# A change to a kernel

A Trainium2 kernel in Tile. Each change is traced through the code before it is run; then its result is given, and at the end why.

## The reference

~~~python
import numpy as np
import jax
import jax.numpy as jnp
def _softmax(x, axis=-1):
    return jax.nn.softmax(x, axis=axis)
def _gelu(x):
    return jax.nn.gelu(x, approximate=True)
def _silu(x):
    return jax.nn.silu(x)
def _sigmoid(x):
    return jax.nn.sigmoid(x)
def _layernorm(x, axis=-1, eps=1e-05):
    m = jnp.mean(x, axis=axis, keepdims=True)
    v = jnp.var(x, axis=axis, keepdims=True)
    return (x - m) / jnp.sqrt(v + eps)
def _scatter_add(tgt, idx, src, axis=0):
    return tgt.at[idx].add(src)
def _segment_sum(src, seg, n):
    return jax.ops.segment_sum(src, seg, n)
kernel_name = 'mk_seq_postln_d1_jaxref_r4_0c7530'
def setup_inputs(seed: int=0):
    np.random.seed(seed)
    _w = jnp.asarray
    def _L0_attn_setup():
        import jax, jax.numpy as jnp
        import numpy as np
        B, T, D = (1, 1024, 256)
        H, KD, VD = (16, 64, 64)
        MIN_THETA, MAX_THETA = (1.0, 10000.0)
        def _sin_cos(t, d, dtype):
            half = d // 2
            p = jnp.arange(half, dtype=dtype) / (half - 1)
            thetas = MIN_THETA * (MAX_THETA / MIN_THETA) ** p
            pos = jnp.arange(t, dtype=dtype)[:, None] / thetas[None, :]
            return (jnp.sin(pos), jnp.cos(pos))
        def _rope(x, sin, cos):
            d = x.shape[-1] // 2
            x_hi, x_lo = (x[..., :d], x[..., d:])
            y_lo = x_lo * cos + x_hi * sin
            y_hi = x_hi * cos - x_lo * sin
            return jnp.concatenate([y_lo, y_hi], axis=-1)
        key = jax.random.key(seed)
        k0, k1, k2 = jax.random.split(key, 3)
        x = jax.random.normal(k0, (B, T, D), dtype=jnp.float32)
        W_in = jax.random.normal(k1, ((2 * KD + VD) * H, D), dtype=jnp.float32) * 0.02
        b_in = jnp.zeros(((2 * KD + VD) * H,), dtype=jnp.float32)
        W_out = jax.random.normal(k2, (D, H * VD), dtype=jnp.float32) * 0.02
        b_out = jnp.zeros((D,), dtype=jnp.float32)
        return {'x': x, 'W_in': W_in, 'b_in': b_in, 'W_out': W_out, 'b_out': b_out}
    _L0_attn_in = _L0_attn_setup()
    def _L0_ffn_setup():
        import jax, jax.numpy as jnp
        import numpy as np
        N_EXPERTS = 16
        TOP_K = int(N_EXPERTS * 0.2)
        EPS = 1e-12
        key = jax.random.key(seed)
        ks = jax.random.split(key, 6)
        B, T, D, H, E = (4, 256, 256, 512, N_EXPERTS)
        x = jax.random.normal(ks[0], (B, T, D), dtype=jnp.float32)
        gate = jax.random.normal(ks[1], (D, E), dtype=jnp.float32)
        W1 = jax.random.normal(ks[2], (E, D, H), dtype=jnp.float32) * (1.0 / np.sqrt(D))
        b1 = jax.random.normal(ks[3], (E, H), dtype=jnp.float32) * 0.02
        W2 = jax.random.normal(ks[4], (E, H, D), dtype=jnp.float32) * (1.0 / np.sqrt(H))
        b2 = jax.random.normal(ks[5], (E, D), dtype=jnp.float32) * 0.02
        return {'x': x, 'gate': gate, 'W1': W1, 'b1': b1, 'W2': W2, 'b2': b2}
    _L0_ffn_in = _L0_ffn_setup()
    _d = {'L0_attn_x': _L0_attn_in['x'], 'L0_attn_W_in': _L0_attn_in['W_in'], 'L0_attn_b_in': _L0_attn_in['b_in'], 'L0_attn_W_out': _L0_attn_in['W_out'], 'L0_attn_b_out': _L0_attn_in['b_out'], 'L0_ffn_gate': _L0_ffn_in['gate'], 'L0_ffn_W1': _L0_ffn_in['W1'], 'L0_ffn_b1': _L0_ffn_in['b1'], 'L0_ffn_W2': _L0_ffn_in['W2'], 'L0_ffn_b2': _L0_ffn_in['b2']}
    _x0 = _d['L0_attn_x']
    _d['L0_attn_x'] = jax.random.normal(jax.random.fold_in(jax.random.key(seed), 1), (4, 1024, 256), dtype=_x0.dtype)
    del _x0
    return _d
def reference(L0_attn_x, L0_attn_W_in, L0_attn_b_in, L0_attn_W_out, L0_attn_b_out, L0_ffn_gate, L0_ffn_W1, L0_ffn_b1, L0_ffn_W2, L0_ffn_b2):
    def _L0_attn_ref(x, W_in, b_in, W_out, b_out):
        import jax, jax.numpy as jnp
        import numpy as np
        B, T, D = (1, 1024, 256)
        H, KD, VD = (16, 64, 64)
        MIN_THETA, MAX_THETA = (1.0, 10000.0)
        def _sin_cos(t, d, dtype):
            half = d // 2
            p = jnp.arange(half, dtype=dtype) / (half - 1)
            thetas = MIN_THETA * (MAX_THETA / MIN_THETA) ** p
            pos = jnp.arange(t, dtype=dtype)[:, None] / thetas[None, :]
            return (jnp.sin(pos), jnp.cos(pos))
        def _rope(x, sin, cos):
            d = x.shape[-1] // 2
            x_hi, x_lo = (x[..., :d], x[..., d:])
            y_lo = x_lo * cos + x_hi * sin
            y_hi = x_hi * cos - x_lo * sin
            return jnp.concatenate([y_lo, y_hi], axis=-1)
        b, t, _ = x.shape
        proj = x @ W_in.T + b_in
        i1, i2 = (KD * H, 2 * KD * H)
        q = proj[..., :i1].reshape(b, t, H, KD).transpose(0, 2, 1, 3)
        k = proj[..., i1:i2].reshape(b, t, H, KD).transpose(0, 2, 1, 3)
        v = proj[..., i2:].reshape(b, t, H, VD).transpose(0, 2, 1, 3)
        sin, cos = _sin_cos(t, KD, x.dtype)
        q = _rope(q, sin, cos)
        k = _rope(k, sin, cos)
        scale = 1.0 / np.sqrt(KD)
        att = jnp.einsum('bhqd,bhkd->bhqk', q, k) * jnp.asarray(scale, x.dtype)
        mask = jnp.tril(jnp.ones((t, t), dtype=bool))
        att = jnp.where(mask[None, None], att, jnp.asarray(-jnp.inf, x.dtype))
        att = jax.nn.softmax(att, axis=-1)
        y = jnp.einsum('bhqk,bhkd->bhqd', att, v)
        y = y.transpose(0, 2, 1, 3).reshape(b, t, H * VD)
        return y @ W_out.T + b_out
    def _L0_ffn_ref(x, gate, W1, b1, W2, b2):
        import jax, jax.numpy as jnp
        import numpy as np
        N_EXPERTS = 16
        TOP_K = int(N_EXPERTS * 0.2)
        EPS = 1e-12
        raw_gate = jax.nn.softmax(jnp.einsum('btd,de->bte', x, gate), axis=-1)
        _, topk_idx = jax.lax.top_k(raw_gate, TOP_K)
        mask = jax.nn.one_hot(topk_idx, raw_gate.shape[-1], dtype=raw_gate.dtype).sum(axis=2)
        gate_topk = mask * raw_gate
        gate_topk = gate_topk / jnp.maximum(jnp.sum(jnp.abs(gate_topk), axis=-1, keepdims=True), EPS)
        hidden = jax.nn.relu(jnp.einsum('btd,edh->bteh', x, W1) + b1)
        expert_out = jnp.einsum('bteh,ehd->bted', hidden, W2) + b2
        return jnp.einsum('bte,bted->btd', gate_topk, expert_out)
    x = L0_attn_x
    x = _layernorm(x + _L0_attn_ref(x, L0_attn_W_in, L0_attn_b_in, L0_attn_W_out, L0_attn_b_out), axis=-1)
    x = _layernorm(x + _L0_ffn_ref(x, L0_ffn_gate, L0_ffn_W1, L0_ffn_b1, L0_ffn_W2, L0_ffn_b2), axis=-1)
    return x
_drawn_inputs = setup_inputs
def setup_inputs(seed=0):
    import zlib
    import numpy as np
    out = dict(_drawn_inputs(seed))
    spreads = {'L0_attn_b_in': (0.0, 0.1), 'L0_attn_b_out': (0.0, 0.1)}
    factors = {'L0_ffn_b1': 5.124, 'L0_ffn_b2': 3.541}
    for name, (base, spread) in spreads.items():
        noise = np.random.default_rng([zlib.crc32(name.encode()), seed]).standard_normal(out[name].shape)
        drawn = base * np.exp(spread * noise) if base else spread * noise
        out[name] = jnp.asarray(drawn.astype(out[name].dtype))
    for name, factor in factors.items():
        out[name] = (out[name] * factor).astype(out[name].dtype)
    return out
~~~

## The kernel

This version passes the check below. Parts that the changes do not touch are left out, as marked.

~~~python
from contextlib import ExitStack
import numpy as np
import concourse.bass as bass
import concourse.tile as tile
from concourse import mybir
from concourse._compat import with_exitstack
from concourse.bass import ds, ts
from concourse.masks import make_causal_mask, make_identity
FP = mybir.dt.float32
I32 = mybir.dt.int32
AF = mybir.ActivationFunctionType
ALU = mybir.AluOpType
AX = mybir.AxisListType
PSUM = bass.MemoryType.PSUM
NO_SYNC = mybir.DependencyInfo(mybir.DependencyClass.NoSync, mybir.DependencyReason.DATA)
P = 128
B, T, D = 4, 1024, 256
H, KD = 16, 64
NP = H // 2
HF = H * KD
DC = D // P
TC = T // P
NG = T // 512
NT = B * T
E, TOPK, FF = 16, 3, 512
FC = FF // P
NTC = NT // P
NTB = NT // 512
LN_EPS = 1e-5
GATE_EPS = 1e-12
BIG = 1e30
S_BITS = 8
# ... lines 33 to 39 stand in the diff
NHUSUAL = E // 2
NUSUAL = NL1 + NL2 + NHUSUAL
W2_AT = DC * FF
B1_AT = W2_AT + FC * D
B2_AT = B1_AT + FC
WROW = B2_AT + D
SCALE = -0.125
def layernorm(nc, pool, acc, c0, n, eps_t):
# ... lines 48 to 54 stand in the diff
    nc.scalar.activation(std, mv[:, :, 1], AF.Sqrt, bias=eps_t)
    rstd = pool.tile([P, n], FP, tag=f"ln_rstd{n}")
# ... lines 57 to 67 stand in the diff
    with ExitStack() as ctx:
        def pool(name, bufs, **kw):
            return ctx.enter_context(tc.tile_pool(name=name, bufs=bufs, **kw))
        xp = pool("a_x", 3)
        wp = pool("a_w", 2)
        rp = pool("a_rope", 1)
# ... lines 74 to 82 left out
        ps_s = pool("ps_s", 4, space=PSUM)
        ps_y = pool("ps_y", 4, space=PSUM)
        xT_v = xT.rearrange("b (c p) t -> b p c t", p=P)
        x_v = x.rearrange("b (c p) d -> b p c d", p=P)
        late = tc.keep_in_program_order
        xts, accs = {}, {}
        def load_x(b, g):
# ... lines 90 to 97 stand in the diff
            return nc.sync.dma_start(out=wqk[n], in_=w_qk[n % NP])
        def load_v(n):
            wv[n] = wp.tile([P, DC, 2 * P], FP, tag="wv", name="wv")
            return nc.sync.dma_start(out=wv[n], in_=w_v[n % NP // 2])
        def load_o(n):
            wo[n] = wop.tile([P, D], FP, tag="wo", name="wo")
            return nc.sync.dma_start(out=wo[n], in_=w_outT[ts(n % NP, P)])
# ... lines 105 to 119 left out
        bo = cp.tile([P, D], FP, tag="bo")
        def load_rest():
            late(nc.sync.dma_start(out=bv, in_=b_v))
            late(nc.sync.dma_start(out=bo, in_=b_out.partition_broadcast(P)))
# ... lines 124 to 144 stand in the diff
                in_=zero.unsqueeze(1).to_broadcast([P, T * D // (P * 512), 512]),
            ))
        rot = {}
        raws, swps = {}, {}
        def project(n, i, g, kind=None):
            b, p = divmod(n, NP)
            if i == 0:
                half = rot[n, 0, g] = qkp.tile([P, 512], FP, tag=f"rotq{g}", name="rotq")
                part = raw = qkp.tile([P, 512], FP, tag="rawq", name="rawq")
                whole = True
            else:
                whole = (n, 1) in rot
# ... lines 157 to 160 left out
                part = raw[:, ts(g, 512)]
            ps = ps_s.tile([P, 512], FP, tag="s", name="pp")
# ... lines 163 to 205 left out
                vds[n // 2] = v_d.tile([NG, 2, 32, 2, 4, 2 * P], FP, tag="v_d", name="v_d")
# ... lines 207 to 263 left out
        order = {}
        def after(i, kind):
            tc.add_manual_dep(i.ins, order[kind].ins.name, NO_SYNC, reason="issue order")
# ... lines 267 to 277 left out
        def turn(n, i, hh, h, kind):
            if n not in turned:
                turned[n] = (
                    tp.tile([P, 2, 4, 29, 32], FP, tag="first", name="t_first"),
                    tp.tile([P, 2, 4, 13, 32], FP, tag="last", name="t_last"),
                )
            n_j = min(4, i + 1 - 4 * h)
            order["turn"] = router.on_dve = after(nc.vector.transpose(
                turned[n][h][:, hh, :, ds(i - 4 * h, n_j, step=7 - 4 * h), :],
                probs[n, i, hh][:, ds(512 * h, n_j * P)].rearrange("p (j u q) -> p u j q", u=4, q=32),
            ), kind)
        st = {}
# ... lines 290 to 307 left out
        def close(n):
# ... lines 309 to 315 left out
            st[n] = yT.rearrange("p i a q -> p (i a q)")
        def out(n, h):
            ps = ps_s.tile([P, 2, D], FP, tag="s", name="oo")
            for v in range(2):
                nc.tensor.matmul(
# ... lines 321 to 327 stand in the diff
        for i, g in ((1, 0), (1, 1), (0, 1), (0, 0)):
            project(0, i, g)
        rotate(0, 1)
        rotate(0, 0, 1)
# ... lines 332 to 338 stand in the diff
        with tc.manual_schedule(engines={mybir.EngineType.PE}):
            for n in range(n_pairs + 2):
                b, p = divmod(n, NP)
                if n == 2:
                    load_router()
# ... lines 344 to 349 stand in the diff
                        ends = scores(n, chunks[k])
                    m, kk = divmod(n * n_slots + k - 2, n_slots)
                    rows = [(qc, h) for h in (1, 0) for qc in chunks[kk] if qc >= 4 * h]
                    def turns(last):
                        qc, h = rows.pop(0)
                        for hh in range(2 if one_of(m) else 0):
                            turn(m, qc, hh, h, last)
                            last = "turn"
                        return last
                    if k == 2:
                        last = turns(last)
                    if k in (2, 5) and ahead:
                        project(n + 1, 0, int(k == 2), last)
                        last = "part"
# ... lines 364 to 402 left out
                        values(m, 2 * (n % 2) + k - 3)
                    if k in (1, 2) and n == 0:
                        values(0, k - 1)
# ... lines 406 to 415 stand in the diff
                            b - 1, accs[b - 1], ps_s, "s", ps_s, "s"
                        )
# ... lines 418 to 444 stand in the diff
        nc = self.nc
        def const(name, shape, pool=self.kp):
            a = self.given[name]
            t = pool.tile(shape, FP, tag=name, name=name)
# ... lines 449 to 459 stand in the diff
        self.gate_sb = self.kp.tile([P, DC, E], FP, tag="gate", name="gate_sb")
        late(nc.sync.dma_start(
            out=self.gate_sb, in_=self.given["gate"].rearrange("(c p) e -> p c e", p=P)
        ))
        c["ones"] = self.kp.tile([P, P], FP, tag="ones", name="ones")
        nc.vector.memset(c["ones"], 1.0)
        c["base_blk"] = self.kp.tile([P, E], FP, tag="base_blk", name="base_blk")
        nc.vector.tensor_scalar_mul(c["base_blk"], c["base"], 1.0 / S)
        self.at = self.kp.tile([P, E], FP, tag="at", name="at")
# ... lines 469 to 482 stand in the diff
        lg = rp.tile(full, FP, tag="lg", name="lg")
        st = {}
        def bc(t):
            return t.unsqueeze(2).to_broadcast(full)
        def turn(tb):
            t = rp.tile([P, DC, 512], FP, tag="x2T", name="x2T")
            for c in range(DC):
                ps = ps_t.tile([P, 512], FP, tag=t_tag, name="x2_ps")
                for u in range(4):
                    nc.tensor.transpose(ps[:, ts(u, P)], acc[:, tb * 4 + u, ts(c, P)], self.ident)
                if c % 2:
                    nc.vector.tensor_copy(t[:, c, :], ps)
                else:
                    nc.scalar.copy(t[:, c, :], ps)
            st["x2T"] = t
        def logits(tb):
            ps = ps_p.tile([P, 4, E], FP, tag=p_tag, name="lg_ps")
# ... lines 500 to 508 left out
        def choose():
# ... lines 510 to 518 left out
            gr = rp.tile([P, TOPK, TC], FP, tag="gr", name="gr")
            tmp = rp.tile(full, FP, tag="tmp", name="tmp")
            picks = rp.tile(full, FP, tag="picks", name="picks")
            hots = []
            rank_b = self.consts["rank"].unsqueeze(1).to_broadcast(full)
            for r in range(TOPK):
                hot = rp.tile(full, FP, tag=f"hot{r}", name=f"hot{r}")
# ... lines 526 to 533 stand in the diff
                    nc.vector.tensor_tensor(picks, picks, hot, ALU.add)
                if r < TOPK - 1:
                    nc.vector.scalar_tensor_tensor(lg, hot, -3e38, lg, ALU.mult, ALU.add)
                nc.vector.tensor_tensor(tmp, hot, pr, ALU.mult)
                nc.vector.tensor_reduce(gr[:, r, :], tmp, AX.X, ALU.add)
                hots.append(hot)
            nc.vector.tensor_tensor(s, gr[:, 0, :], gr[:, 1, :], ALU.add)
# ... lines 541 to 555 stand in the diff
                nc.tensor.matmul(
                    ps[:, i, :, :], lhsT=self.consts[k], rhs=st["picks"], start=True, stop=True
                )
            tot = rp.tile([P, E, TC], FP, tag="tot", name="tot")
            nc.vector.tensor_copy(tot, ps[:, 1, :, :].rearrange("p c e -> p e c"))
            slot = rp.tile(full, FP, tag="slot", name="slot")
            nc.vector.tensor_copy(slot, ps[:, 0, :, :])
# ... lines 563 to 573 left out
            nc.vector.tensor_tensor(self.at, upto[:, :, TC - 1], shift, ALU.add)
            nc.vector.tensor_tensor(slot, slot, tot.rearrange("p e c -> p c e"), ALU.add)
            slots = rp.tile([P, TOPK, TC], I32, tag="slots", name="slots")
            for r in range(TOPK):
                nc.vector.tensor_tensor(st["tmp"], st["hots"][r], slot, ALU.mult)
                nc.vector.tensor_reduce(st["m"], st["tmp"], AX.X, ALU.add)
                nc.vector.tensor_copy(slots[:, r, :], st["m"])
# ... lines 581 to 600 stand in the diff
        return cnt
    def blocks(self, cnt, tag, bits=S_BITS):
        nc = self.nc
        i = self.rp.tile([P, E], I32, tag="int", name="int")
# ... lines 605 to 612 left out
    def upto(self, n, tag):
        nc, g = self.nc, n.shape[1]
        incl = self.kp.tile([P, g], FP, tag=tag + "i", name=tag + "i")
        nc.vector.tensor_tensor_scan(incl, n, self.zeros[:, :g], 0.0, ALU.add, ALU.add)
        excl = self.kp.tile([P, g], FP, tag=tag + "e", name=tag + "e")
        nc.vector.tensor_tensor(excl, incl, n, ALU.subtract)
        return incl, excl
# ... lines 620 to 626 stand in the diff
        nc.vector.tensor_tensor(rise[:, : g - 1], step[:, 1:], step[:, : g - 1], ALU.subtract)
# ... lines 628 to 655 stand in the diff
        nc.vector.tensor_scalar_min(et, et, float(g - 1))
        if g > E:
            over = rp.tile([P, NL2], FP, tag="over", name="over")[:, :n_tiles]
            nc.vector.tensor_scalar(over, et, float(E), -float(E), ALU.is_ge, ALU.mult)
# ... lines 660 to 681 stand in the diff
        self.nc.vector.tensor_scalar_max(out, out, 0.0)
        self.nc.vector.tensor_tensor(out, out, n, ALU.min)
        return out
    def first_list(self):
        full = self.blocks(self.count(), "full")
        incl, excl = self.upto(full, "f")
        out = self.tiles(0, NL1, self.consts["base_blk"], incl, excl, S)
        self.done = self.taken(excl, full, NL1, "done")
        return out
    def second_lists(self):
        nc, kp = self.nc, self.kp
        cnt = self.count()
        nc.vector.tensor_scalar_add(cnt, cnt, float(P - 1))
        n = kp.tile([P, 2 * E], FP, tag="items", name="items")
        start = kp.tile([P, 2 * E], FP, tag="start", name="start")
        whole, odd = n[:, :E], n[:, E:]
        half = self.blocks(cnt, "rest", S_BITS - 1)
        pairs = self.blocks(cnt, "pairs")
        nc.vector.scalar_tensor_tensor(odd, pairs, -2.0, half, ALU.mult, ALU.add)
        nc.vector.tensor_tensor(whole, pairs, self.done, ALU.subtract)
        nc.vector.tensor_tensor(start[:, :E], self.consts["base_blk"], self.done, ALU.add)
        nc.vector.tensor_tensor(start[:, E:], self.consts["base_blk"], pairs, ALU.add)
        incl, excl = self.upto(n, "r")
        wide = self.tiles(1, NL2, start, incl, excl, S)
        done = self.taken(excl, n, NL2, "gone")
        nc.vector.tensor_tensor(start, start, done, ALU.add)
        nc.vector.tensor_scalar_mul(start, start, float(SH))
        nc.vector.tensor_tensor(n, n, done, ALU.subtract)
        nc.vector.tensor_scalar_mul(whole, whole, float(SH))
        incl, excl = self.upto(n, "s")
# ... lines 712 to 725 stand in the diff
        yp = pool("m_y", 8)
        op = pool("m_out", NTC // 4)
# ... lines 728 to 731 left out
        ps_r = pool("ps_r", 1, space=PSUM)
        wall_v = wall.rearrange("(e p) r -> e p r", p=P)
        st = {}
        lists = [first, None, None]
        order = [(0, i) for i in range(NL1)]
# ... lines 737 to 741 left out
        def of(t):
            k, i = order[t]
            return lists[k], i
        def halves(t):
            return 1 if order[t][0] == 2 else SH
        def sums_of(t):
# ... lines 748 to 770 stand in the diff
                for h in range(nh):
# ... lines 772 to 780 stand in the diff
            for f0 in range(0, FC, per):
                ps = ps_h.tile([P, per, n], FP, tag="h")
                for f in range(f0, f0 + per):
                    for c in range(DC):
                        nc.tensor.matmul(
                            ps[:, f - f0, :], lhsT=w[:, ds(c * FF + f * P, P)], rhs=xg[:, c, :n],
                            start=(c == 0), stop=(c == DC - 1),
                        )
                for f in range(f0, f0 + per):
                    nc.scalar.activation(
                        hid[:, f, :n], ps[:, f - f0, :], AF.Relu, bias=w[:, ds(B1_AT + f, 1)]
# ... lines 792 to 799 stand in the diff
                for f in range(FC):
                    nc.tensor.matmul(
                        ps[:, h, :], lhsT=hid[:, f, ts(h, P)], rhs=w[:, ds(W2_AT + f * D, D)],
                        start=(f == 0), stop=(f == FC - 1),
                    )
            y = yp.tile([P, SH, D], FP, tag="y")
            nc.vector.tensor_tensor(
                y[:, :nh], ps[:, :nh],
                w[:, ds(B2_AT, D)].unsqueeze(1).to_broadcast([P, nh, D]), ALU.add,
            )
# ... lines 810 to 820 stand in the diff
                    tc.declare_no_dep(
# ... lines 822 to 842 stand in the diff
        res = [op.tile([P, 4, D], FP, tag="r", name="res") for _ in range(n_k)]
        def first_sums():
            for k, r in enumerate(res):
# ... lines 846 to 863 stand in the diff
                        expert_out(t - 1)
                    hidden(t)
                    for go in side.get(t, []):
                        go()
                    if t0 < t < t1 - 1:
# ... lines 869 to 876 left out
        def statistics(k):
# ... lines 878 to 881 left out
            stats = sp.tile([P, 4, 6], FP, tag="o_stats", name="o_stats")
# ... lines 883 to 891 left out
        def scale(k):
            r, rstd, mv = res[k], rstds[k], mvs[k]
# ... lines 894 to 902 left out
        with tc.manual_schedule(engines={mybir.EngineType.DVE, mybir.EngineType.Activation}):
# ... lines 904 to 906 left out
                    scale(k - 1)
            scale(n_k - 1)
# ... lines 909 to 915 stand in the diff
    ap_ = ctx.enter_context(tc.tile_pool(name="acc", bufs=2))
    ident = cp.tile([P, P], FP, tag="ident")
    make_identity(nc, ident)
    eps_t = cp.tile([P, 1], FP, tag="eps")
    nc.vector.memset(eps_t, LN_EPS)
# ... lines 921 to 941 stand in the diff
    thetas = np.float32(1.0) * np.float32(10000.0) ** p
    pos = np.arange(T, dtype=np.float32)[:, None] / thetas[None, :]
    sin, cos = np.sin(pos).T, np.cos(pos).T
    return (
        np.ascontiguousarray(np.concatenate([cos] * 4), dtype=np.float32),
        np.ascontiguousarray(np.concatenate([sin, -sin] * 2), dtype=np.float32),
    )
def expert_rows(w1, b1, w2, b2):
    rows = [
# ... lines 951 to 955 left out
    return np.concatenate(rows, axis=2).reshape(E * P, WROW)
def kernel(**inputs):
# ... lines 958 to 963 left out
    given = {
# ... lines 965 to 968 left out
        "b_qk": b_in[: 2 * HF].reshape(2, NP, P).transpose(2, 0, 1),
        "b_v": b_in[2 * HF :].reshape(NP, P).T,
        "w_outT": i["L0_attn_W_out"].T,
        "b_out": i["L0_attn_b_out"],
        "cos": cos_t,
        "sin": sin_t,
# ... lines 975 to 984 stand in the diff
    nc = bacc.Bacc("TRN2", target_bir_lowering=False, num_devices=1)
    arrays, args = {}, []
    for name, a in given.items():
        a = np.ascontiguousarray(a)
        arrays[f"in_{name}_dram"] = a
        args.append(
            nc.dram_tensor(f"in_{name}_dram", a.shape, mybir.dt.from_np(a.dtype), kind="ExternalInput").ap()
        )
    args.append(nc.dram_tensor("out_0_dram", (B, T, D), FP, kind="ExternalOutput").ap())
# ... lines 994 to 997 left out
~~~

## The check

Each version is built for the chip and then run in the instruction-level simulator with its race detector on. The run must end, and the outputs must be finite and agree with the reference within bounds. A version can fail by a data race, a semaphore race, a deadlock, NaN or inf, wrong values, a read of memory that it has not written, or a refusal by the build. The simulator fills memory that was never written with NaN and refuses most reads of bytes that still belong to an earlier tile. Tile gives a tile its slot at its first write; tiles of one tag take their slots in the order in which the code first writes them, while other ready work may be reordered; a deadlock over slots is found when the kernel is built. The race detector takes semaphore waits and drains, with what follows from them, as order. Queue order serves between TensorE's matmuls and transposes, except in the row-tile case below; on another engine it does not order a compute instruction's write after an earlier compute instruction's read, whatever the distance. It also counts as data races, when nothing orders them, two engines on one PSUM bank and 32-partition quadrant, reads included; two matmuls from different row tiles of one tiling mode into one bank and quadrant; and two Pool instructions in which different Q7 cores both read or both write the same 16 partitions, the cores being counted from each operand's start partition. A wait on an engine's compute instruction covers its earlier compute instructions. Most reads of SBUF or PSUM bytes last written under another tensor's name are refused, padding included.

## Change 1, to the kernel above

~~~diff
--- before.py
+++ after.py
@@ -33,7 +33,9 @@
 S = 1 << S_BITS
 SH = S // P
 REG = NT // S
-NBLK = E * REG + 1
+NBLK = E * (REG + 1) + 1
+DX = D + 8
+ID, GT, RK = D, D + 2, D + 5
 NL1 = -(-(TOPK * (NT - T) - E * (S - 1)) // S)
 NL2 = TOPK * NT // S - NL1
 NHALF = (TOPK * NT + E * (P - 1)) // P - TOPK * NT // P
@@ -48,7 +50,7 @@
     stats = pool.tile([P, n, 6], FP, tag=f"ln_stats{n}")
     mv = pool.tile([P, n, 2], FP, tag=f"ln_mv{n}")
     for i in range(n):
-        nc.vector.bn_stats(stats[:, i, :], acc[:, c0 + i, :])
+        nc.vector.bn_stats(stats[:, i, :], acc[:, c0 + i, :D])
     for i in range(n):
         nc.vector.bn_aggr(mv[:, i, :], stats[:, i, :])
     std = pool.tile([P, n], FP, tag=f"ln_std{n}")
@@ -57,11 +59,11 @@
     nc.vector.reciprocal(rstd, std)
     for i in range(n):
         nc.vector.tensor_scalar(
-            acc[:, c0 + i, :], acc[:, c0 + i, :], mv[:, i, 0:1], rstd[:, i : i + 1],
+            acc[:, c0 + i, :D], acc[:, c0 + i, :D], mv[:, i, 0:1], rstd[:, i : i + 1],
             ALU.subtract, ALU.mult,
         )
 def attention(
-    tc, ap_, ident, eps_t, zero, router, x_a, x_b, sums, v_d,
+    tc, ap_, ident, eps_t, zero, router, sums, v_d,
     x, xT, w_qk, w_v, b_qk, b_v, w_outT, b_out, cos_t, sin_t,
 ):
     nc = tc.nc
@@ -90,8 +92,8 @@
             xts[b, g] = xp.tile([P, DC, 512], FP, tag="xT", name="xT")
             return nc.sync.dma_start(out=xts[b, g], in_=xT_v[b, :, :, ts(g, 512)])
         def load_acc(b):
-            accs[b] = ap_.tile([P, TC, D], FP, tag="acc", name="acc")
-            late(nc.sync.dma_start(out=accs[b], in_=x_v[b]))
+            accs[b] = ap_.tile([P, TC, DX], FP, tag="acc", name="acc")
+            late(nc.sync.dma_start(out=accs[b][:, :, :D], in_=x_v[b]))
         wqk, wv, wo = {}, {}, {}
         def load_qk(n):
             wqk[n] = wp.tile([P, DC, 2, P], FP, tag="wqk", name="wqk")
@@ -124,21 +126,21 @@
             load_acc(0)
         def load_router():
             router.start(late)
-            for d in (x_b, *sums):
+            for d in sums:
                 late(nc.sync.dma_start(
                     out=d[NT:].rearrange("(p h) d -> p (h d)", p=P), in_=zero
                 ))
         def residual(b, h):
-            a = accs[b][:, ts(h, TC // 2), :]
+            a = accs[b][:, ts(h, TC // 2), :D]
             after(nc.gpsimd.tensor_tensor(
                 a, a, bo.unsqueeze(1).to_broadcast([P, TC // 2, D]), ALU.add,
             ), "divide")
         def normalise(b, small):
             layernorm(nc, small, accs[b], 0, TC, eps_t)
-            for d in ([x_a] if b < B - 1 else []) + [x_b, sums[0]]:
-                nc.sync.dma_start(
-                    out=d[ds(b * T, T)].rearrange("(c p) d -> p c d", p=P), in_=accs[b]
-                )
+            nc.sync.dma_start(
+                out=sums[0][ds(b * T, T)].rearrange("(c p) d -> p c d", p=P),
+                in_=accs[b][:, :, :D],
+            )
             late(nc.sync.dma_start(
                 out=sums[1][ds(b * T, T)].rearrange("(p c) d -> p (c d)", p=P)
                 .rearrange("p (k n) -> p k n", n=512),
@@ -321,7 +323,7 @@
                     ps[:, v, :], lhsT=st[n][:, ts(2 * h + v, P)], rhs=wo[n],
                     start=True, stop=True,
                 )
-            return accs[n // NP][:, ds(2 * h, 2), :], ps
+            return accs[n // NP][:, ds(2 * h, 2), :D], ps
         chunks = [(7,), (6,), (5,), (4,), (3, 2), (1, 0)]
         n_slots = len(chunks)
         n_pairs = B * NP
@@ -332,7 +334,7 @@
         for cc in (2, 3):
             values(0, cc)
         load_rest()
-        plan = {}
+        plan, ahead_plan = {}, {}
         first = []
         def one_of(n):
             return 0 <= n < n_pairs
@@ -344,6 +346,8 @@
                 for k in range(n_slots):
                     here, before, ahead = (one_of(n + i) for i in (0, -1, 1))
                     part, ends, last = None, [], "scores"
+                    for go in ahead_plan.pop((n, k), []):
+                        go()
                     if k == 2 and before:
                         product(n - 1, 1)
                     if here:
@@ -406,10 +410,12 @@
                     if k in (0, 4):
                         if n < 2 and k == 4 * (1 - n):
                             residual(0, n)
-                        if p == NP - 1 and b + 1 < B:
-                            residual(b + 1, k // 4)
+                        if p == 0 and 0 < b < B:
+                            residual(b, k // 4)
                     for go in plan.pop((n, k), []):
                         go()
+                    if k == 2 and p == NP - 1 and b + 1 < B:
+                        load_acc(b + 1)
                     if k == 1 and p == 1 and 0 < b < B:
                         normalise(b - 1, sp)
                         steps, place, scatters = router.batch(
@@ -418,27 +424,26 @@
                         for i, go in enumerate(steps):
                             plan[n + i // 2, (3, 5, 1, 3)[i]] = [go]
                         plan[n + 2, 3] = [place]
-                        for i in range(3):
-                            for slot, c0, c1 in ((0, 0, 2), (1, 2, 4), (5, 4, 8)):
-                                plan[n + 3 + i, slot] = scatters[8 * i + c0 : 8 * i + c1]
+                        at = [(n + 2 + i, i2, 1) for i, i2 in ((0, 4), (0, 5))]
+                        at += [(n + 3 + i // 6, i % 6, 1) for i in range(18)]
+                        at += [(n + 3 + i // 2, 2 * (i % 2), 0) for i in range(4)]
+                        for (m, slot, end), go in zip(sorted(at), scatters):
+                            (plan if end else ahead_plan).setdefault((m, slot), []).append(go)
                         if b == B - 1:
-                            plan[n + 6, 1] = [lambda: first.extend(router.first_list())]
-                            plan[n + 6, 3] = [
-                                lambda: first[1](router.on_dve), lambda: first[2](ps_s, "s")
-                            ]
+                            plan.setdefault((n + 6, 1), []).append(
+                                lambda: first.extend(router.first_list())
+                            )
                 if b + 1 < B:
-                    if p == 3:
-                        load_acc(b + 1)
                     if p == 4:
                         late(load_x(b + 1, 0))
                     if p == 6:
                         late(load_x(b + 1, 1))
-            assert not plan
-        return first[0], accs[B - 1], lambda small: normalise(B - 1, small)
+            assert not plan and not ahead_plan
+        return first, accs[B - 1], lambda small: normalise(B - 1, small)
 class Router:
-    def __init__(self, tc, ctx, ident, given, table):
+    def __init__(self, tc, ctx, ident, given, xs):
         self.tc, self.nc = tc, tc.nc
-        self.ident, self.given, self.table = ident, given, table
+        self.ident, self.given, self.xs = ident, given, xs
         self.kp = ctx.enter_context(tc.tile_pool(name="r_keep", bufs=1))
         self.rp = ctx.enter_context(tc.tile_pool(name="r_tmp", bufs=1))
     def start(self, late):
@@ -449,11 +454,9 @@
             late(nc.sync.dma_start(out=t, in_=a.partition_broadcast(P) if len(a.shape) == 1 else a))
             return t
         c = self.consts = {
-            "dump": const("dump", [P, S], self.rp),
             "rank": const("rank", [P, E]),
             "base": const("base", [P, E]),
             "tile": const("tile", [P, NL2]),
-            "part": const("part", [P, 1]),
             "tok": const("tok", [P, NTC]),
             "tri": const("tri", [P, P]),
         }
@@ -469,14 +472,7 @@
         nc.vector.tensor_copy(self.at, c["base"])
         self.zeros = self.kp.tile([P, E * TC], FP, tag="zeros", name="zeros")
         nc.vector.memset(self.zeros, 0.0)
-        rows = self.rp.tile([P, S, 2], FP, tag="rows", name="blank")
-        nc.vector.memset(rows[:, :, 1], 0.0)
-        nc.vector.tensor_copy(rows[:, :, 0], c["dump"])
-        flat = rows.rearrange("p q j -> p (q j)")
-        blocks = self.table.rearrange("(k q) j -> k (q j)", q=S)
-        for k in range(0, NBLK, P):
-            n = min(P, NBLK - k)
-            late(nc.sync.dma_start(out=blocks[k : k + n], in_=flat[:n]))
+        late(nc.sync.dma_start(out=self.xs[(NBLK - 1) * S :], in_=self.given["pad"]))
     def batch(self, b, acc, ps_t, t_tag, ps_p, p_tag):
         nc, rp, kp, tc = self.nc, self.rp, self.kp, self.tc
         full = [P, TC, E]
@@ -526,8 +522,9 @@
                 nc.vector.tensor_reduce(m, lg, AX.X, ALU.max)
                 nc.vector.tensor_tensor(hot, lg, bc(m), ALU.is_equal)
                 nc.vector.tensor_tensor(hot, hot, rank_b, ALU.mult)
-                nc.vector.tensor_reduce(m, hot, AX.X, ALU.max)
-                nc.vector.tensor_tensor(hot, rank_b, bc(m), ALU.is_equal)
+                best = acc[:, :, RK + r]
+                nc.vector.tensor_reduce(best, hot, AX.X, ALU.max)
+                nc.vector.tensor_tensor(hot, rank_b, bc(best), ALU.is_equal)
                 if r == 0:
                     nc.vector.tensor_copy(picks, hot)
                 else:
@@ -541,15 +538,15 @@
             nc.vector.tensor_tensor(s, s, gr[:, 2, :], ALU.add)
             nc.vector.tensor_scalar_max(s, s, GATE_EPS)
             nc.vector.reciprocal(s, s)
-            pair = rp.tile([P, TOPK, TC, 2], FP, tag="pair", name="pair", bufs=2)
             nc.vector.tensor_tensor(
-                pair[:, :, :, 1], gr, s.unsqueeze(1).to_broadcast([P, TOPK, TC]), ALU.mult
+                acc[:, :, GT : GT + TOPK].rearrange("p c r -> p r c"), gr,
+                s.unsqueeze(1).to_broadcast([P, TOPK, TC]), ALU.mult,
             )
             nc.vector.tensor_copy(
-                pair[:, :, :, 0],
-                self.consts["tok"][:, ts(b, TC)].unsqueeze(1).to_broadcast([P, TOPK, TC]),
-            )
-            st.update(m=m, tmp=tmp, picks=picks, hots=hots, pair=pair)
+                acc[:, :, ID:GT],
+                self.consts["tok"][:, ts(b, TC)].unsqueeze(2).to_broadcast([P, TC, GT - ID]),
+            )
+            st.update(m=m, tmp=tmp, picks=picks, hots=hots)
         def place():
             ps = ps_p.tile([P, 2, TC, E], FP, tag=p_tag, name="cnt_ps")
             for i, k in enumerate(("tri", "ones")):
@@ -581,20 +578,22 @@
             st["slots"] = slots
         def scatter(c, r):
             i = nc.gpsimd.indirect_dma_start(
-                out=self.table,
+                out=self.xs,
                 out_offset=bass.IndirectOffsetOnAxis(ap=st["slots"][:, r, c : c + 1], axis=0),
-                in_=st["pair"][:, r, c, :], in_offset=None,
-            )
-            tc.declare_no_dep(
-                i.ins, group=f"scatter{b}", reason="the entries of two scatters differ"
-            )
-            tc.add_to_no_dep_group(f"scatter{b}", i.ins)
+                in_=acc[:, c, :], in_offset=None,
+            )
+            self.apart(i, f"scatter{b}", "two tokens of an expert have two rows")
             tc.add_manual_dep(
                 i.ins, self.behind.ins.name, NO_SYNC, reason="issue order"
             )
+            if b == B - 1:
+                self.behind = i
         return [
             lambda: turn(0), lambda: logits(0), lambda: turn(1), lambda: logits(1),
         ], place, [lambda c=c, r=r: scatter(c, r) for c in range(TC) for r in range(TOPK)]
+    def apart(self, i, group, reason):
+        self.tc.declare_no_dep(i.ins, group=group, reason=reason)
+        self.tc.add_to_no_dep_group(group, i.ins)
     def count(self):
         cnt = self.rp.tile([P, E], FP, tag="cnt", name="cnt")
         self.nc.vector.tensor_tensor(cnt, self.at, self.consts["base"], ALU.subtract)
@@ -620,7 +619,7 @@
     def tiles(self, k, n_tiles, start, incl, excl, q):
         nc, rp, kp = self.nc, self.rp, self.kp
         g, n_blk = start.shape[1], NBLK * S // q
-        qh = q // P
+        full = [P, n_tiles, g]
         step = rp.tile([P, 2 * E], FP, tag="step", name="step")[:, :g]
         nc.vector.tensor_tensor(step, start, excl, ALU.subtract)
         rise = rp.tile([P, 2 * E], FP, tag="rise", name="rise")[:, :g]
@@ -628,28 +627,11 @@
         nc.vector.tensor_scalar(
             rise[:, g - 1 :], step[:, g - 1 :], -1.0, 4.0 * n_blk, ALU.mult, ALU.add
         )
-        past = rp.tile([P, 2 * E], FP, tag="past", name="past")[:, :g]
-        nc.vector.tensor_scalar(past, incl, self.consts["part"], 1.0, ALU.is_le, ALU.mult)
-        nc.vector.tensor_tensor(past, past, rise, ALU.mult)
-        blk = rp.tile([P, 1], FP, tag="blk", name="blk")
-        nc.vector.tensor_reduce(blk, past, AX.X, ALU.add)
-        nc.vector.tensor_tensor(blk, blk, step[:, 0:1], ALU.add)
-        nc.vector.tensor_tensor(blk, blk, self.consts["part"], ALU.add)
-        nc.vector.tensor_scalar_min(blk, blk, float((NBLK - 1) * S // q))
-        idx = rp.tile([P, 1], I32, tag="idx", name="idx")
-        nc.vector.tensor_copy(idx, blk)
-        np_ = -(-n_tiles // 32) * 32
-        rows = rp.tile([P, q, 2], FP, tag=f"rows{q}" if q < S else "rows", name="rows")
-        i = nc.gpsimd.indirect_dma_start(
-            out=rows[:np_].rearrange("p q j -> p (q j)"), out_offset=None,
-            in_=self.table.rearrange("(k q) j -> k (q j)", q=q),
-            in_offset=bass.IndirectOffsetOnAxis(ap=idx[:np_], axis=0),
-        )
-        self.tc.add_manual_dep(i.ins, self.behind.ins.name, NO_SYNC, reason="issue order")
+        tile_n = self.consts["tile"][:, :n_tiles]
         le = rp.tile([P, NL2, 2 * E], FP, tag="le", name="le")[:, :n_tiles, :g]
         nc.vector.tensor_tensor(
-            le, incl.unsqueeze(1).to_broadcast([P, n_tiles, g]),
-            self.consts["tile"][:, :n_tiles].unsqueeze(2).to_broadcast([P, n_tiles, g]), ALU.is_le,
+            le, incl.unsqueeze(1).to_broadcast(full), tile_n.unsqueeze(2).to_broadcast(full),
+            ALU.is_le,
         )
         et = rp.tile([P, NL2], FP, tag="et", name="et")[:, :n_tiles]
         nc.vector.tensor_reduce(et, le, AX.X, ALU.add)
@@ -660,22 +642,24 @@
             nc.vector.tensor_tensor(et, et, over, ALU.add)
         expert = kp.tile([P, n_tiles], I32, tag=f"expert{k}", name=f"expert{k}")
         nc.vector.tensor_copy(expert, et)
-        plain = rp.tile([P, 2, S], FP, tag="plain", name="plain")[:, :, :q]
-        ids = kp.tile([P, qh, n_tiles], I32, tag=f"ids{k}", name=f"ids{k}")
-        gates = kp.tile([P, qh, n_tiles], FP, tag=f"gates{k}", name=f"gates{k}")
-        def part(behind):
-            i = nc.vector.tensor_copy(plain[:np_], rows[:np_].rearrange("p q j -> p j q"))
-            self.tc.add_manual_dep(i.ins, behind.ins.name, NO_SYNC, reason="issue order")
-        def turn(ps_pool, tag):
-            ps = ps_pool.tile([P, 2, qh, np_], FP, tag=tag, name="ids_ps")
-            for j in range(2):
-                for h in range(qh):
-                    nc.tensor.transpose(
-                        ps[:, j, h, :], plain[:np_, j, ts(h, P)], self.ident[:np_, :np_]
-                    )
-            nc.vector.tensor_copy(ids, ps[:, 0, :, :n_tiles])
-            nc.vector.tensor_copy(gates, ps[:, 1, :, :n_tiles])
-        return (expert, ids, gates), part, turn
+        rank = kp.tile([P, n_tiles], FP, tag=f"rank{k}", name=f"rank{k}")
+        nc.vector.tensor_scalar(rank, et, -1.0, float(E), ALU.mult, ALU.add)
+        nc.vector.tensor_tensor(le, le, rise.unsqueeze(1).to_broadcast(full), ALU.mult)
+        blk = rp.tile([P, NL2], FP, tag="blk", name="blk")[:, :n_tiles]
+        nc.vector.tensor_reduce(blk, le, AX.X, ALU.add)
+        nc.vector.scalar_tensor_tensor(blk, blk, step[:, 0:1], tile_n, ALU.add, ALU.add)
+        nc.vector.tensor_scalar_min(blk, blk, float(n_blk - 1))
+        block = kp.tile([P, n_tiles], I32, tag=f"block{k}", name=f"block{k}")
+        nc.vector.tensor_copy(block, blk)
+        return expert, block, rank
+    def ends(self):
+        i = self.kp.tile([P, E], I32, tag="ends", name="ends")
+        self.nc.vector.tensor_copy(i, self.at)
+        def pad(e):
+            v = self.nc.sync.value_load(i[0:1, e : e + 1], min_val=0, max_val=(NBLK - 1) * S)
+            d = self.nc.sync.dma_start(out=self.xs[ds(v, P)], in_=self.given["pad"][:P])
+            self.apart(d, f"scatter{B - 1}", "the rows behind an expert's last")
+        return [lambda e=e: pad(e) for e in range(E)]
     def taken(self, excl, n, limit, tag):
         out = self.kp.tile([P, n.shape[1]], FP, tag=tag, name=tag)
         self.nc.vector.tensor_scalar(out, excl, -1.0, float(limit), ALU.mult, ALU.add)
@@ -712,14 +696,15 @@
         self.used = kp.tile([P, 1], I32, tag="used", name="used")
         nc.vector.tensor_copy(self.used, incl[:, 2 * E - 1 :])
         return wide, self.tiles(2, NHALF, start, incl, excl, P)
-def moe(tc, router, first, last_norm, acc, ident, eps_t, wall, x_a, x_b, sums, out):
+def moe(tc, router, first, last_norm, acc, ident, eps_t, wall, xs, sums, out):
     nc = tc.nc
     with ExitStack() as ctx:
         def pool(name, bufs, **kw):
             return ctx.enter_context(
                 tc.tile_pool(name=name, bufs=bufs, reuse_waits="tile", **kw)
             )
-        xp = pool("m_x", 8)
+        xp = pool("m_x", 7)
+        gp = pool("m_g", 8)
         wp = pool("m_w", 5)
         xgp = pool("m_xg", 2)
         hp = pool("m_h", 2)
@@ -748,23 +733,31 @@
             return sums[1 if NUSUAL - 6 <= t < NUSUAL else t % 2]
         def behind(i):
             tc.add_manual_dep(i.ins, router.behind.ins.name, NO_SYNC, reason="issue order")
+            router.behind = i
             return i
+        rows_v = {
+            1: xs.rearrange("(k p) d -> k p d", p=P),
+            SH: xs.rearrange("(k p h) d -> k p (h d)", p=P, h=SH),
+        }
         def load(t):
-            (expert, _, _), i = of(t)
+            (expert, block, _), i = of(t)
+            nh = halves(t)
+            x = xp.tile([P, SH, DX], FP, tag="x", name="x")
+            k = nc.sync.value_load(
+                block[0:1, i : i + 1], min_val=0, max_val=NBLK * SH // nh - 1
+            )
+            d = nc.sync.dma_start(
+                out=x[:, :nh].rearrange("p h d -> p (h d)"),
+                in_=rows_v[nh][ds(k, 1)].rearrange("o p r -> (o p) r"),
+            )
+            if t < NL1:
+                router.apart(d, f"scatter{B - 1}", "whole blocks of the earlier batches")
             w = wp.tile([P, WROW], FP, tag="w", name="w")
             e = nc.sync.value_load(expert[0:1, i : i + 1], min_val=0, max_val=E - 1)
             nc.sync.dma_start(out=w, in_=wall_v[ds(e, 1)].rearrange("o p r -> (o p) r"))
-            st[t] += [w]
-        def gather(t):
-            (_, ids, _), i = of(t)
-            x = xp.tile([P, SH, D], FP, tag="x", name="x")
-            for h in range(halves(t)):
-                router.behind = behind(nc.gpsimd.indirect_dma_start(
-                    out=x[:, h, :], out_offset=None, in_=x_a if t < NL1 else x_b,
-                    in_offset=bass.IndirectOffsetOnAxis(ap=ids[:, h, i : i + 1], axis=0),
-                ))
-            st[t] = [x]
+            st[t] = [x, w]
         def turn(t):
+            (_, _, rank), i = of(t)
             x, nh = st[t][0], halves(t)
             ps = ps_t.tile([P, DC, S], FP, tag="t")
             for c in range(DC):
@@ -772,9 +765,21 @@
                     nc.tensor.transpose(ps[:, c, ts(h, P)], x[:, h, ts(c, P)], ident)
             xg = xgp.tile([P, DC, S], FP, tag="xg")
             nc.vector.tensor_copy(xg[:, :, : nh * P], ps[:, :, : nh * P])
-            st[t].append(xg)
+            ids = gp.tile([P, SH], I32, tag="ids", name="ids")
+            nc.vector.tensor_copy(ids[:, :nh], x[:, :nh, ID])
+            mine = gp.tile([P, SH, TOPK], FP, tag="mine", name="mine")
+            nc.vector.tensor_scalar(
+                mine[:, :nh], x[:, :nh, RK : RK + TOPK], rank[:, i : i + 1], 1.0,
+                ALU.is_equal, ALU.mult,
+            )
+            nc.vector.tensor_tensor(
+                mine[:, :nh], mine[:, :nh], x[:, :nh, GT : GT + TOPK], ALU.mult
+            )
+            gates = gp.tile([P, SH], FP, tag="gates", name="gates")
+            nc.vector.tensor_reduce(gates[:, :nh], mine[:, :nh], AX.X, ALU.add)
+            st[t] += [xg, ids, gates]
         def hidden(t):
-            _, w, xg = st[t]
+            _, w, xg, _, _ = st[t]
             n = halves(t) * P
             hid = hp.tile([P, FC, S], FP, tag="hid")
             per = 512 // n
@@ -792,8 +797,7 @@
                     )
             st[t].append(hid)
         def expert_out(t):
-            _, w, _, hid = st.pop(t)
-            (_, ids, gates), i = of(t)
+            _, w, _, ids, gates, hid = st.pop(t)
             nh = halves(t)
             ps = ps_o.tile([P, SH, D], FP, tag="o")
             for h in range(nh):
@@ -810,11 +814,11 @@
             before = None
             for h in range(nh):
                 router.on_dve = nc.vector.tensor_scalar(
-                    y[:, h, :], y[:, h, :], gates[:, h, i : i + 1], 1.0, ALU.mult, ALU.mult
+                    y[:, h, :], y[:, h, :], gates[:, h : h + 1], 1.0, ALU.mult, ALU.mult
                 )
             for h in range(nh):
                 s = behind(nc.gpsimd.indirect_dma_start(
-                    out=sums_of(t), out_offset=bass.IndirectOffsetOnAxis(ap=ids[:, h, i : i + 1], axis=0),
+                    out=sums_of(t), out_offset=bass.IndirectOffsetOnAxis(ap=ids[:, h : h + 1], axis=0),
                     in_=y[:, h, :], in_offset=None, compute_op=ALU.add,
                 ))
                 if before is not None:
@@ -822,21 +826,23 @@
                         s.ins, before.ins, reason="an expert has a token once: other rows"
                     )
                 before = s
+                if spread_rows and t >= 5:
+                    spread_rows.pop(0)()
         steps, place, scatters = router.batch(B - 1, acc, ps_t, "t", ps_r, "r")
         side = {1: steps[:1], 2: steps[1:3], 3: steps[3:], 5: [place]}
-        for i, go in enumerate(scatters):
-            side.setdefault(6 + i // 8, []).append(go)
-        later = []
+        spread_rows = scatters
+        def row():
+            spread_rows.pop(0)()
         def second():
-            for k, (tiles, *go) in enumerate(router.second_lists()):
-                lists[1 + k] = tiles
-                later.append(go)
-        def begun():
-            for part, go in later:
-                part(router.on_dve)
-                go(ps_r, "r")
-        side[9] = [second]
-        side[14] = [begun]
+            lists[1:] = router.second_lists()
+        for t in range(6, 14):
+            side[t] = [row]
+        side[9].append(second)
+        ends = []
+        for t in range(8, 16):
+            side.setdefault(t, []).append(
+                lambda: [ends.pop(0)() for _ in range(2)] if ends or ends.extend(router.ends()) is None else 0
+            )
         sums_v = [s[:NT].rearrange("(p c) d -> p c d", p=P) for s in sums]
         out_v = out.rearrange("b t d -> (b t) d").rearrange("(p c) d -> p c d", p=P)
         n_k = NTC // 4
@@ -846,18 +852,14 @@
                 nc.sync.dma_start(out=r, in_=sums_v[0][:, ts(k, 4), :])
         side[NUSUAL - 4] = [first_sums]
         def run(t0, t1, begun=lambda: None):
-            with tc.manual_schedule(engines={mybir.EngineType.PE}):
-                for t in range(t0, t0 + 6):
-                    gather(t)
-                    if t < t0 + 4:
-                        load(t)
+            with tc.manual_schedule(engines={mybir.EngineType.PE, mybir.EngineType.SP}):
+                for t in range(t0, t0 + 4):
+                    load(t)
                 begun()
                 turn(t0)
                 for t in range(t0, t1):
                     if t + 4 < t1:
                         load(t + 4)
-                    if t + 6 < t1:
-                        gather(t + 6)
                     if t + 1 < t1:
                         turn(t + 1)
                     if t == t1 - 1:
@@ -909,7 +911,7 @@
 @with_exitstack
 def block_kernel(
     ctx, tc, x, xT, w_qk, w_v, b_qk, b_v, w_outT, b_out, cos_t, sin_t, gate, wall, rank_t, base_t,
-    tile_t, dump_t, part_t, tok_t, tri_t, out,
+    tile_t, pad_t, tok_t, tri_t, out,
 ):
     nc = tc.nc
     cp = ctx.enter_context(tc.tile_pool(name="const", bufs=1))
@@ -921,21 +923,19 @@
     zero = cp.tile([P, 512], FP, tag="zero")
     nc.gpsimd.memset(zero, 0.0)
     dp = ctx.enter_context(tc.tile_pool(name="dram", bufs=1, space=bass.MemoryType.DRAM))
-    x_a = dp.tile([NT - T, D], FP, tag="x_a", name="x_a")
-    x_b = dp.tile([NT + S, D], FP, tag="x_b", name="x_b")
     sums = [dp.tile([NT + S, D], FP, tag=f"sums{i}", name=f"sums{i}") for i in range(2)]
-    table = dp.tile([NBLK * S, 2], FP, tag="table", name="table")
+    xs = dp.tile([NBLK * S, DX], FP, tag="xs", name="xs")
     v_d = ctx.enter_context(tc.tile_pool(name="v_dram", bufs=2, space=bass.MemoryType.DRAM))
     given = {
-        "gate": gate, "rank": rank_t, "base": base_t, "tile": tile_t, "dump": dump_t,
-        "part": part_t, "tok": tok_t, "tri": tri_t,
+        "gate": gate, "rank": rank_t, "base": base_t, "tile": tile_t, "pad": pad_t,
+        "tok": tok_t, "tri": tri_t,
     }
-    router = Router(tc, ctx, ident, given, table)
+    router = Router(tc, ctx, ident, given, xs)
     first, acc, last_norm = attention(
-        tc, ap_, ident, eps_t, zero, router, x_a, x_b, sums, v_d,
+        tc, ap_, ident, eps_t, zero, router, sums, v_d,
         x, xT, w_qk, w_v, b_qk, b_v, w_outT, b_out, cos_t, sin_t,
     )
-    moe(tc, router, first, last_norm, acc, ident, eps_t, wall, x_a, x_b, sums, out)
+    moe(tc, router, first, last_norm, acc, ident, eps_t, wall, xs, sums, out)
 def rope_tables():
     half = KD // 2
     p = np.arange(half, dtype=np.float32) / np.float32(half - 1)
@@ -975,10 +975,12 @@
         "gate": i["L0_ffn_gate"],
         "wall": expert_rows(i["L0_ffn_W1"], i["L0_ffn_b1"], i["L0_ffn_W2"], i["L0_ffn_b2"]),
         "rank": np.arange(E, 0, -1, dtype=np.float32),
-        "base": (np.arange(E) * REG * S).astype(np.float32),
+        "base": (np.arange(E) * (REG + 1) * S).astype(np.float32),
         "tile": np.arange(NL2, dtype=np.float32),
-        "dump": (NT + np.arange(S)).astype(np.float32),
-        "part": np.arange(P, dtype=np.float32)[:, None],
+        "pad": np.pad(
+            np.repeat((NT + np.arange(S, dtype=np.float32))[:, None], GT - ID, axis=1),
+            ((0, 0), (ID, DX - GT)),
+        ),
         "tok": np.arange(NT, dtype=np.float32).reshape(NTC, P).T,
         "tri": np.triu(np.ones((P, P), np.float32), 1),
     }
~~~

### Trace

1. Hunks in order.
- Constants: NBLK becomes E*(REG+1)+1. Rows get DX = 264 columns, with ID = 256, GT = 258, RK = 261.
- layernorm, `residual`, `out`, `load_acc`: sliced to `:D`. `normalise` writes only `sums[0]` and the late `sums[1]` DMA.
- Attention loop: `load_acc(b + 1)` moves from p == 3 to p == 7, k == 2; `residual(b)` moves to p == 0; the scatters are spread over `plan` and `ahead_plan`.
- Router: `table` becomes `xs`; tags `rows`, `pair`, `plain`, `idx` go; ranks and gates go into `acc`; `tiles` computes `block` and `rank`; `ends` is new.
- moe: direct loads from `xs`, pool `m_g`, `mine`/`gates`/`ids` per tile, scatters interleaved with the adds, SP in the manual schedule.
- Host: `base`, `pad`.

2. Sizes. S = 256, SH = 2, REG = 16, NBLK = 273, so `xs` has 69888 rows. NL1 = ceil((9216 - 4080)/256) = 21, NL2 = 27, NHALF = 14320//128 - 96 = 15, NUSUAL = 56. RK + TOPK = 264 = DX, so the columns tile exactly. An expert's region is 4352 rows against at most 4096 tokens.

3. Is every byte of a scattered row written? `in_=acc[:, c, :]` reads 264 columns. Columns 0..255 come from the load and the norm, 256..257 from the `tok` copy, 258..260 from the gate product and 261..263 from `best` for r = 0, 1, 2. `slots` comes from `hots`, and Tile tracks the acc writes. All are written.

4. Do the gates match the expert? `best` is the max of `hot * rank_b`, that is 16 - e. In `tiles`, et is e after `over`, and `rank` = -et + 16. `is_equal` picks the one column, times GT of the same r; the rearranged output puts gr[:, r, c] in acc[:, c, GT + r]. Agreement is exact in small integers.

5. Block number. Formerly step[0] + sum(past*rise) + tile, by partition; now `le` (1.0 where incl <= tile) times `rise`, reduced, plus `step[:, 0:1]` plus `tile_n`. `et` is reduced before `le` is overwritten, in order of dependence. Past the last group the sum telescopes to 4*n_blk + tile, clamped to n_blk - 1: 272 at q = 256, 545 at q = 128. Both lie in the pad written by `start` at row 69632. The `value_load` bounds are 272 and 545 too. base_blk = 17e is exact.

6. Can a load meet unwritten rows? First list: whole 256-row blocks of batches 0..2, at least 21 of them, so no dump tile. Later lists cover ceil(cnt/128)*128 rows; `pad(e)` writes [at, at + 128), which covers the tail. The worst v is base + 4096, and +128 stays under base + 4352; for e = 15 the end 69504 is inside. A wide tile with a tail has its padding within the last 128 rows. The NaN question closes on `ds(v, P)`.

7. Padding rows in the adds: ids are NT + j with j distinct inside one pad; the dump block has 256 distinct ids. With view `(k p h)`, row 2p + h goes to half h, so the halves name disjoint rows, as the no-dep between halves requires. Indices are also unique inside each DMA, which the Trainium skill's DMA page demands for accumulate. Gates are 0 there, as rank is never 0.

8. Do both consumers agree on the layout? The transpose of `x[:, h, ts(c, P)]` fills columns h*128.., hid is read by `ts(h, P)`, and `ids[:, h : h + 1]` is the same p and h. Yes.

9. Attention scatter plan, batch b-1 with n = 8b + 1. `at` has 2 + 18 + 4 = 24 entries, equal to the 24 scatters. The first is (n+2, 4), after place at (n+2, 3); the last is (n+5, 5) = 8b + 6. For b = 3 that is 30, and `first_list` is at (31, 1), within the 34 trips. Ahead keys (n+3,0), (n+3,2), (n+4,0), (n+4,2) are all popped. The assert holds. `first` has three items, as `of` unpacks.

10. Slots of `acc`, bufs = 2. load_acc(2) comes at n = 15, k = 2; acc[0] is last read by scatters at n = 14. load_acc(3) comes at 23, last read at 22. residual(b) at p = 0 follows the load at 8b - 1. Products for pair 8b enter acc only through `out`, after that load. No circular wait is visible; part of the output timing is left out.

11. moe scatter count. `place` runs at t = 5. At t = 6 expert_out(5) pops 2 and `row` 1; each trip takes 3; at t = 13 the count is 24. From expert_out(13) on, `if spread_rows` guards. No empty pop. `ends`: t = 8 fills 16 and pops 2; eight trips pop 16. `at` is final since t = 5.

12. Is a batch-3 write racing a declared-apart load? Loads t < 21 read whole blocks below each expert's batch-2 end; batch-3 scatters start at that end; pads start at the batch-3 end. They are disjoint in bytes. Pads against scatters of the same group are disjoint too. Do loads t < 21 still wait for batches 0..2? Those are in groups scatter0..2, not exempt; load(0) is traced before any batch-3 scatter and takes those waits, and the later ones follow it on SP by the manual schedule. Load(21), traced at t = 17, is not declared apart, so it depends on all 24 scatters (done by t = 13) and 16 pads (by t = 15). This matters because DMA queues do not order a read after a write, per the Trainium skill's DMA page; the semaphore waits are Tile's.

13. SP manual order and deadlock. At t, load(t+4) takes the w slot of t-1 (5 bufs), freed by expert_out(t-1), which stands later in the text but runs on PE, DVE and Pool. Its inputs are loads issued earlier on SP. Load(12) waits for expert_out(7); the pads of t = 8 sit behind it on SP, and expert_out(7) does not need them. At the start load(0..3) precede last_norm's sums DMAs; the loads need the first list and batches 0..2, and nothing from last_norm. `x` has 7 slots and `gp` 8, against about 5 and 3 live. Lists are set at t = 9, before load(21) at 17. No cycle.

14. Pool order: `behind` now moves at every add and batch-3 scatter, a chain in program order. Scatters at t = 6 wait on DVE slots fed by PE steps at t = 1..5, all earlier than the queued adds' needs. No cycle.

15. Legality and space. `mine` is a tensor_scalar with a [P,1] fp32 scalar; `scalar_tensor_tensor` inputs all start at partition 0; fp32 to int32 copies are of integers below 2^24. No new PSUM use. `acc` adds 512 bytes, while `m_x` falls from 16384 to 14784 and the `rows` tiles vanish. `part` and `dump` have no printed user left.

16. Weighing. The riskiest access is the tail read of `xs` by loads t >= 21, closed by `ds(v, P)` with the undeclared dependence of those loads. The exempt loads close by disjoint rows. What remains is how the builder keeps group members in its history when pads and scatters mix, which printed lines do not show. The forecast is a pass.

Verdict before the run: it passes the check (chance of passing: 80 in 100).

### Result

The version produced NaN or inf.

~~~text
NonfiniteError: xs_74 has 12408 nan elements, 18.359375%
~~~

## Trying a fix

12408 elements at 18.359375% make a read of 67584 = 256 * 264, one wide load; 12408 / 264 = 47 unwritten rows. Step 6 puts a wide tile's padding in its last 128 rows, but `second_lists` also passes `odd` through `self.tiles(1, NL2, start, incl, excl, S)`. An odd remainder holds r = 1 to 128 tokens (`blocks` likely being a floor), starts at block base_blk + pairs, and is still loaded as 256 rows. `pad(e)` writes only through r + 127, leaving 128 - r rows: 47 when r is 81. The old table was filled everywhere. `ds(v, P)` set this off. A repair must cover S rows behind `at`; loading odd items narrowly would change the lists. The other pad, at `(NBLK - 1) * S`, is already whole.

~~~diff
--- before.py
+++ after.py
@@ -658,5 +658,5 @@
         def pad(e):
             v = self.nc.sync.value_load(i[0:1, e : e + 1], min_val=0, max_val=(NBLK - 1) * S)
-            d = self.nc.sync.dma_start(out=self.xs[ds(v, P)], in_=self.given["pad"][:P])
+            d = self.nc.sync.dma_start(out=self.xs[ds(v, S)], in_=self.given["pad"])
             self.apart(d, f"scatter{B - 1}", "the rows behind an expert's last")
         return [lambda e=e: pad(e) for e in range(E)]
~~~

With 256 pad rows, any wide tile that begins at or below an expert's end is written whole. The worst end is base + 4096 + 256 = base + 4352, exactly the next region, so no pad reaches another expert or the dump block; the largest bound ends at 69888, the size of `xs`. The 256 ids are distinct and fit `sums`. The remaining risk is a second fault hidden behind the NaN, such as ordering among the declared-apart accesses. Chance of passing: 85 in 100.

The patched version passed the check.

The run bears out the pad length as the cause; the remainder of 81 is inferred, and the floor in `blocks` is a guess at left-out lines, marked as likely. The patch cures the fault, with each pad's write doubled and nothing of the change undone; the patched version was not run on a chip. Which items of the wide list are `odd` is known only at run time, while `halves(t)` fixes the length of a load at the build.

## Why change 1 failed

The deciding rule comes from the code and the check: every row that a load reads must be written first, for the longest load that can start at the shortest remainder. Before the change, the removed loop in `start` filled all of `table` with dump entries, so unused slots named valid dump rows.

A chip would meet the fault too (not run): stale `ID` values become indices of an accumulating scatter, which may hit real rows or leave the tensor.

The trace in hindsight. Step 6 went wrong: "Later lists cover ceil(cnt/128)*128 rows" and "A wide tile with a tail has its padding within the last 128 rows". It assumed that a wide tile always stands for a `whole` block, where a tail exceeds 128 tokens. The printed code shows otherwise: `incl, excl = self.upto(n, "r")` runs over all 32 groups, and `self.taken(excl, n, NL2, "gone")` is subtracted from both halves.

Steps 4 and 5 are right about `over`, the rank and the block number, but neither asks what an `odd` group in the wide list reads.

Step 16 named the right access, the tail read of `xs`, but closed it with `ds(v, P)`, the line that the patched version had to lengthen, and put the remaining doubt on dependence groups. Step 2 already held what the cure needs: a region of 4352 rows leaves room for 256 behind 4096 tokens.

To carry over. When a full initialisation of a buffer is replaced by padding behind the data, compare the pad's length with the longest read that can start at the shortest remainder, for every list that can take that remainder.
